# A change to a kernel

A Trainium2 kernel in raw Bass. Each change is traced through the code before it is run; then its result is given, and at the end why.

## The inputs

From the reference program:

~~~python
kernel_name = 'mk_metaformer_d4_conv_nhwc128_r4_2532b5'
~~~

The reference program's inputs, by name, type and shape:

~~~text
x: float32 [1, 128, 128, 32]
L0_conv_ln_in_w: float32 [32]
L0_conv_ln_in_b: float32 [32]
L0_conv_Wga: float32 [32, 32]
L0_conv_bga: float32 [32]
L0_conv_Wla: float32 [32, 32]
L0_conv_bla: float32 [32]
L0_conv_Wgb: float32 [32, 32]
L0_conv_bgb: float32 [32]
L0_conv_Wlb: float32 [32, 32]
L0_conv_blb: float32 [32]
L0_conv_ln_o_w: float32 [32]
L0_conv_ln_o_b: float32 [32]
L0_conv_Wgo: float32 [32, 32]
L0_conv_bgo: float32 [32]
L0_conv_Wlo: float32 [32, 32]
L0_conv_blo: float32 [32]
L0_ffn_gate_w: float32 [16, 32]
L0_ffn_gate_b: float32 [16]
L0_ffn_weight1: float32 [16, 33, 128]
L0_ffn_weight2: float32 [16, 129, 32]
L1_conv_mask: float32 [1, 128, 128]
L1_conv_w_ap: float32 [32, 32]
L1_conv_b_ap: float32 [32]
L1_conv_w_ag: float32 [32, 32]
L1_conv_b_ag: float32 [32]
L1_conv_w_bp: float32 [32, 32]
L1_conv_b_bp: float32 [32]
L1_conv_w_bg: float32 [32, 32]
L1_conv_b_bg: float32 [32]
L1_conv_w_g: float32 [32, 32]
L1_conv_b_g: float32 [32]
L1_conv_w_z: float32 [32, 32]
L1_conv_b_z: float32 [32]
L1_conv_ln_in_w: float32 [32]
L1_conv_ln_in_b: float32 [32]
L1_conv_ln_out_w: float32 [32]
L1_conv_ln_out_b: float32 [32]
L1_ffn_W: float32 [32, 32]
L1_ffn_V: float32 [32, 32]
L1_ffn_gamma: float32 [32]
L1_ffn_beta: float32 [32]
L2_conv_W: float32 [9, 32, 32]
L2_ffn_W: float32 [32, 32]
L2_ffn_V: float32 [32, 32]
L2_ffn_gamma: float32 [32]
L2_ffn_beta: float32 [32]
L3_conv_norm_g: float32 [32]
L3_conv_norm_b: float32 [32]
L3_conv_w1: float32 [32, 64]
L3_conv_b1: float32 [64]
L3_conv_w2: float32 [32, 64]
L3_conv_b2: float32 [64]
L3_conv_wg: float32 [32, 32]
L3_conv_bg: float32 [32]
L3_conv_onorm_g: float32 [32]
L3_conv_onorm_b: float32 [32]
L3_conv_wo: float32 [32, 32]
L3_conv_bo: float32 [32]
L3_ffn_router_w: float32 [32, 8]
L3_ffn_router_b: float32 [8]
L3_ffn_expert_w: float32 [8, 32, 32]
L3_ffn_expert_b: float32 [8, 32]
~~~

## The kernel

This version passes the check below. Parts that the changes do not touch are left out, as marked.

~~~python
from contextlib import ExitStack
import concourse.bass as bass
from concourse import mybir
from concourse.alu_op_type import AluOpType as ALU
F32 = mybir.dt.float32
I32 = mybir.dt.int32
BF16 = mybir.dt.bfloat16
ACT = mybir.ActivationFunctionType
AX = mybir.AxisListType
N = 128
C = 32
G, S = 4, 32
NC = N * C
GC = G * C
BANK = 512
# ... lines 16 to 18 left out
SQ = S // Q
E0, K0, H0 = 16, 8, 128
SEG = N // E0
SEGI = N // SEG
SEGT = SEGI * N
E3 = 8
SLOTS = 4
# ... lines 26 to 32 stand in the diff
NCH = NC // CHUNK
NS = NCH // STREAMS
NCH_N = N // CHUNK
NS_N = NCH_N // STREAMS
STREAM_ORDER = ((0, 1), (1, 0))
ROWCH = N // CHUNK
ROWS_S = ROWCH // STREAMS
GENERAL_ROUNDS = G * NCH - 1
GENERAL_SCANS = ROWCH - 1
# ... lines 42 to 48 stand in the diff
FAR = 1.0e30
FIXED_TOL = 2.0 ** -22
SCAN_TOL = 2.0 * FIXED_TOL
PAR = {}
_at = 0
for _name, _count in (
    [(f"{l}_w", 160) for l in ("L0", "L1", "L3")] + [(f"{l}_wo", 32) for l in ("L0", "L1", "L3")]
    + [(f"{l}_{v}", 1) for l in ("L0", "L1", "L3") for v in ("lnw", "lnb", "low", "lob")]
    + [("gate", E0), ("gate_b", 1), ("conv", TAPS * C)]
    + [(f"{l}_{v}", n) for l in ("R1", "R2") for v, n in (("W", C), ("VT", C), ("gamma", 1), ("beta", 1))]
# ... lines 59 to 72 left out
        self.name, self.s, self.at = name, {}, {}
# ... lines 74 to 80 left out
def build(nc, x_d, par_d, row_d, mask_d, w1_d, w2_d, w2l_d, out_d):
    with ExitStack() as ctx:
        def sb(name, shape, dt=F32):
            return ctx.enter_context(nc.sbuf_tensor(name, shape, dt))
# ... lines 85 to 87 left out
        XC = sb("x_cols", [N, NC])
# ... lines 89 to 91 left out
        AB = sb("ab", [N, 2 * NC])
# ... lines 93 to 95 left out
        TMP = sb("tmp", [N, 2, 2 * BANK])
        par = sb("par", [GC, NPAR])
        row = sb("row", [1, NROW])
        mask = sb("mask", [N, N])
        stats = sb("stats", [N, 4, N])
        moments = sb("moments", [N, Q, SQ * G, 3])
        ident = sb("ident", [N, N])
        d32 = sb("d32", [N, C])
        d16 = sb("d16", [N, E0])
        e16 = sb("e16", [E0, SEG, E0])
# ... lines 106 to 111 stand in the diff
        shift = sb("shift", [N, N])
        eps = sb("eps", [N, 4])
        onesf = sb("onesf", [1, N])
        warm_out = sb("warm_out", [1, 32])
        wp = {l: sb(f"wp_{l}", [GC, 2, 5 * C]) for l in TRIS}
        wo = {l: sb(f"wo_{l}", [GC, 2, GC]) for l in TRIS}
        bo = {l: sb(f"bo_{l}", [N, C]) for l in TRIS}
# ... lines 119 to 122 left out
        gate_cent = sb("gate_cent", [GC, E0])
        fold = sb("fold", [GC, GC])
        gw = sb("gw", [GC, 2, N])
        PSUM = ctx.enter_context(nc.psum_tensor("psum", [N, 8 * BANK], F32))
        def bank(b, cols=BANK, n=1):
            return PSUM[:, b * BANK:b * BANK + (n - 1) * BANK + cols]
        def blocks(t):
            return t[:, 0:NC].rearrange("p (g s c) -> p g s c", g=G, s=S)
        def pcol(name, rows=GC):
            a, n = PAR[name]
            return par[0:rows, a:a + n]
# ... lines 134 to 142 left out
        const_dve = sem("const_dve")
        const_act = sem("const_act")
        X_LOADED = [[(x_in[q * LOADS // Q], 16 * G)] for q in range(Q)]
        families = {
            "norm": "moments:8 std:8 rstd:8 centred:8 z:8",
            "scale": "moments:8 std:8 rstd:8 z:8",
            "turn": "zt_ps:8 zt:8",
            "weights": "w_half:4 w_dve:4 w_pe:1",
            "ones": "one:8",
            "tri": "zt_ps:8 zt:8 proj:32 sig:32 gate:32 lin:32 k_ps:8 k_act:4 k_dve:4 kt_ps:8 kt:8"
                   " o_ps:8 o_sq:8 o_sum:8 o_std:8 o_rstd:8 o_rg:8 o_mul:8 xg:8 xb:8 done:8",
            "turn_x": "ps:8 act:4 dve:4",
            "rec": "w_sum:1 w_cent:1 w_half:2 w_dve:1 w_pe:1 wx_ps:8 wx:8 bn:4 bnc:2 bn_ps:3 std1:1 bnw:5 step_ps:56 step_y0:29 step_y1:29 edge_ps:2"
                   " edge:3 chk:4 chk_ps:1 flag:2 y_ps:8 done:8",
        }
        shared = {}
        def stage(name, kinds, own="", src=None, dst=None, scratch=None, eps=0, e2=0.0):
            L = Stage(name, src, dst, scratch, eps, e2)
            for kind in kinds.split():
                if kind not in shared:
                    shared[kind] = [0, {}]
                    for word in families[kind].split():
                        shared[kind][1][word.split(":")[0]] = sem(f"{kind}_{word.split(':')[0]}")
                before, sems = shared[kind]
                shared[kind][0] += 1
                for word in families[kind].split():
                    key, n = word.split(":")
                    L.s[key], L.at[key] = sems[key], before * int(n)
            for key in own.split():
                L.s[key], L.at[key] = sem(f"{name}_{key}"), 0
# ... lines 173 to 177 left out
        f0 = stage("F0", "scale turn", "w_gate w_dve lg_ps lg_act pad best top neg cand_ps cand fin mk_ps mk sel exp esum tot_ps tot w wt_ps"
                   " wt_act wt_dve pool_ps pl plt_ps plt h_ps h o_ps outm_ps outm y_ps done", src=XC, eps=1, e2=0.0)
        t1 = stage("L1", "norm weights ones tri", src=XC, scratch=XR, eps=0, e2=EPS)
        r1 = stage("R1", "scale turn rec", "g_ps g_y0 g_y1 g_edge_ps g_edge g_turned", src=XC, eps=1, e2=0.0)
        v1 = stage("V1", "turn_x", src=XC, dst=XR)
        sc = stage("SC", "norm turn", "pads w_dve w_pool conv row0 row1 kept size chk chk_ps flag g_conv g_row0 g_row1 g_turned"
                   " y_ps done", src=XR, eps=2, e2=0.0)
        v2 = stage("V2", "turn_x", src=XR, dst=XC)
        r2 = stage("R2", "scale turn rec", "g_ps g_y0 g_y1 g_edge_ps g_edge g_turned", src=XC, eps=1, e2=0.0)
        t3 = stage("L3", "norm weights ones tri", src=XC, scratch=XR, eps=0, e2=EPS)
        f3 = stage("F3", "norm ones turn", "w_dve w_pe rank hot rt_ps top diff sg e_ps e_mul e_half e_last e_quart e_sum done", src=XC, eps=1, e2=0.0)
# ... lines 189 to 193 left out
        t1.ready = [[(f0.s["done"], min(2 * (q % 4) + 2 + SEGI * (q // 4), SEGI // 2))] for q in range(Q)]
        r1.ready = x_chunks(t1)
        v1.ready = x_done(r1)
        sc.ready = [turned(v1)] * Q
        v2.ready = x_done(sc)
        r2.ready = [turned(v2)] * Q
        t3.ready = x_chunks(r2)
        f3.ready = x_chunks(t3)
        for L in (t0, t1, t3, f3):
            L.function = ACT.Sigmoid
        f0.function = ACT.Exp
        f0.outputs_of, r1.outputs_of = t0, t1
        t3.banks_free = x_done(r2)
# ... lines 207 to 219 left out
        def ln_dve_step(dve, L, u):
            X4 = by_block(L.src) if L is sc else blocks(L.src).rearrange("p g s c -> p s g c")
            Z4 = by_block(Z)
            STD, RSTD = ln_parts()
            q, before = u, u - 1
# ... lines 225 to 232 left out
            if 0 <= before < Q:
                r, c = slice(SQ * before, SQ * u), last_channel(L)
                dve.wait_ge(L.s["std"], L.at["std"] + before + 1)
                dve.reciprocal(RSTD[:, before], STD[:, before]).then_inc(L.s["rstd"], 1)
                if "centred" not in L.s:
                    return
                dve.wait_ge(L.s["moments"], L.at["moments"] + before + 1)
# ... lines 240 to 242 left out
        def ln_act_step(act, L, u):
            STD, _ = ln_parts()
# ... lines 245 to 260 left out
        def ln_pool_step(pool, L, u):
            q = u - 1
            if 0 <= q < Q:
# ... lines 264 to 272 left out
                _, RSTD = ln_parts()
                pool.tensor_tensor(Z4[:, r, :, 0:c], values[:, r, :, 0:c],
                                   RSTD[:, q].unsqueeze(3).to_broadcast([N, SQ, G, c]), ALU.mult).then_inc(L.s["z"], 1)
# ... lines 276 to 293 left out
        def turn_pe(pe, L, b, src, ps="zt_ps", act="zt_act", dve="zt_dve"):
# ... lines 295 to 299 left out
        def turn_copy(eng, L, b, dst, done, ps="zt_ps"):
# ... lines 301 to 339 left out
        def consts_dve(dve):
            dve.wait_ge(const_pool, POOL_CONSTS)
            i3 = ident[:, :]
            dve.tensor_reduce(d32[:, :], i3.rearrange("p (g c) -> p c g", g=G), AX.X, ALU.add).then_inc(const_dve, 1)
            dve.tensor_reduce(m4[:, :], i3.rearrange("p (g c) -> p g c", g=G), AX.X, ALU.add).then_inc(const_dve, 1)
            dve.tensor_reduce(d16[:, :], i3.rearrange("p (s e) -> p e s", e=E0), AX.X, ALU.add).then_inc(const_dve, 1)
            dve.tensor_reduce(m8[:, :], i3.rearrange("p (s e) -> p s e", e=E0), AX.X, ALU.add).then_inc(const_dve, 1)
            dve.wait_ge(const_dve, 4)
            g_c = [N, G, C]
            dve.tensor_scalar(cent[:, :].rearrange("p (g c) -> p g c", g=G), m4[:, :].unsqueeze(2).to_broadcast(g_c),
                              -1.0 / C, None, ALU.mult).then_inc(const_dve, 1)
            dve.wait_ge(const_dve, 5)
            dve.tensor_tensor(cent[:, :], cent[:, :], ident[:, :], ALU.add).then_inc(const_dve, 1)
            dve.tensor_scalar(same32[:, :, :], d32[:, :].unsqueeze(1).to_broadcast(g_c), 1.0 / G, None, ALU.mult)\
                .then_inc(const_dve, 1)
            dve.tensor_copy(same16[:, :, :], d16[:, :].unsqueeze(1).to_broadcast([N, SEG, E0])).then_inc(const_dve, 1)
            dve.tensor_copy(e16[:, :, :], d16[0:E0, :].unsqueeze(1).to_broadcast([E0, SEG, E0])).then_inc(const_dve, 1)
            dve.tensor_scalar(fold[:, :].rearrange("p (g c) -> p g c", g=G), m4[:, :].unsqueeze(2).to_broadcast(g_c),
                              d32[:, C - 1:C], -1.0, ALU.mult, ALU.mult).then_inc(const_dve, 1)
# ... lines 359 to 364 stand in the diff
                pe.matmul(out, lnb_at, w0, start=False, stop=False)
            return pe.matmul(out, last[0:1, :, :], b, start=False, stop=True)
        def by_groups(w, k):
            shape = [GC, k, G, C]
            return w.rearrange("p (k c) -> p k c", k=k).unsqueeze(2).to_broadcast(shape), \
                m4[:, :].unsqueeze(1).unsqueeze(3).to_broadcast(shape)
        TRI_W = 4
        def tri_weights1_dve(dve, L):
            l, sm = L.name, L.s["w_half"]
# ... lines 374 to 377 left out
            dve.wait_ge(sm, L.at["w_half"] + 2)
            dve.tensor_tensor(wotmp[l][:, 0:GC].rearrange("p (g c) -> p g c", g=G),
                              wotmp[l][:, GC:].unsqueeze(1).to_broadcast([GC, G, C]),
                              m4[:, :].unsqueeze(2).to_broadcast([GC, G, C]), ALU.mult).then_inc(sm, 1)
        def tri_weights2_dve(dve, L):
            l, sm = L.name, L.s["w_dve"]
            dve.wait_ge(L.s["w_pe"], L.at["w_pe"] + 1)
            dve.wait_ge(const_dve, DVE_CONSTS)
            dve.tensor_tensor(wp[l][:, :, :], bank(L.wbank)[:, 0:5 * C].unsqueeze(1).to_broadcast([GC, 2, 5 * C]),
                              m2[:, :].unsqueeze(2).to_broadcast([GC, 2, 5 * C]), ALU.mult).then_inc(sm, 1)
# ... lines 388 to 390 left out
            if L is t0:
                dve.tensor_copy(gate_cent[:, :], bank(L.wbank)[:, 320:320 + E0]).then_inc(f0.s["w_gate"], 1)
        def tri_weights_pe(pe, L):
            l = L.name
            pe.wait_ge(const_dve, DVE_CONSTS)
            pe.wait_ge(L.s["w_half"], L.at["w_half"] + TRI_W)
            pe.matmul(bank(L.wbank)[:, 160:192], pcol(f"{l}_lob", C).to_broadcast([C, N]), pcol(f"{l}_wo", C),
# ... lines 398 to 400 left out
            if L is t0:
                pe.matmul(bank(L.wbank)[:, 320:320 + E0], cent[:, :], pcol("gate"), start=True, stop=True)
            fold_biases(pe, bank(L.wbank)[:, 0:5 * C], scaled[l][:, :], prow(f"{l}_b"), lnb_at[l][:, :], pcol(f"{l}_w", C))\
                .then_inc(L.s["w_pe"], 1)
# ... lines 405 to 412 left out
        def tri_pe(pe, L):
            l = L.name
            def project(s):
# ... lines 416 to 418 left out
                for h in range(2):
                    rows = slice(h * HALF_ROWS, (h + 1) * HALF_ROWS)
# ... lines 421 to 424 left out
            for b in range(S // 4):
                turn_z_pe(pe, L, b)
                if b == ahead:
                    pe.wait_ge(L.s["w_dve"], L.at["w_dve"] + TRI_W)
# ... lines 429 to 450 left out
            def out_project(b):
# ... lines 452 to 454 left out
                for k in range(4):
                    for h in range(2):
                        rows = slice(h * HALF_ROWS, (h + 1) * HALF_ROWS)
# ... lines 458 to 482 left out
        def tri_act(act, L, after):
            for s in range(S):
                act.wait_ge(L.s["proj"], L.at["proj"] + s + 1)
                act.activation(GATE[:, s * GC:(s + 1) * GC].rearrange("p (h g c) -> p h g c", h=2, g=2),
                               slot(s)[:, :, :, 4 * C:], ACT.Sigmoid).then_inc(L.s["gate"], 1)
                if s >= SLOTS:
                    act.wait_ge(L.s["lin"], L.at["lin"] + s - SLOTS + 1)
                act.activation(SIG[:, s % SLOTS, :].rearrange("p (h g w) -> p h g w", h=2, g=2),
                               slot(s)[:, :, :, 0:2 * C], ACT.Sigmoid).then_inc(L.s["sig"], 1)
# ... lines 492 to 584 left out
        def tri_pool(pool, L, after):
            X4 = blocks(L.src)
            XB = L.scratch
            pool.wait_ge(L.s["w_dve"], L.at["w_dve"] + TRI_W)
# ... lines 589 to 592 left out
            for t in range(TRI_LN + LN_STEPS if after else S // 4 + 4):
                b = t - 3
                if 0 <= b < S // 4:
                    pool.wait_ge(L.s["o_rstd"], L.at["o_rstd"] + b + 1)
                    g = GATE[:, b * BANK:(b + 1) * BANK].rearrange("p (n c) -> p n c", c=C)
                    pool.tensor_tensor(g, g, stats[:, 3, 16 * b:16 * b + 16].unsqueeze(2).to_broadcast([N, 16, C]),
                                       ALU.mult).then_inc(L.s["o_rg"], 1)
                b = t - 4
                if 0 <= b < S // 4:
                    pool.wait_ge(L.s["o_mul"], L.at["o_mul"] + b + 1)
                    pool.tensor_tensor(X4[:, :, 4 * b:4 * b + 4, :].rearrange("p g s c -> p s g c"),
                                       XB[:, b * BANK:(b + 1) * BANK].rearrange("p (s g c) -> p s g c", s=4, g=G),
                                       TMP[:, b % 2, 0:BANK].rearrange("p (s g c) -> p s g c", s=4, g=G), ALU.add)\
# ... lines 606 to 621 left out
                src = bank(b % 4).rearrange("p (c n) -> p c n", c=4)
                if odd:
                    eng.tensor_copy(dst[:, 4 * b:4 * b + 4, :], src).then_inc(V.s["dve"], 1)
                else:
                    eng.activation(dst[:, 4 * b:4 * b + 4, :], src, ACT.Copy).then_inc(V.s["act"], 1)
        LOG = AB[:, 0:SEGT + K0]
        REPL = AB[:, SEGT + K0:2 * (SEGT + K0)]
# ... lines 629 to 635 stand in the diff
        small = sb("small", [N, 16])
        pool32 = sb("pool32", [N, C])
        pool_g = sb("pool_g", [N, G, C])
        w1 = sb("w1", [GC, E0 // G, H0])
        w1_bias = sb("w1_bias", [E0, H0])
        w2 = sb("w2", [H0, E0, C])
        w2l = sb("w2l", [C, E0])
        hid = sb("hid", [N, E0])
        pooled = sb("pooled", [GC, E0 // G, G])
        o2 = sb("o2", [C, SEG, E0])
        outm = sb("outm", [N, SEG, C])
        def f0_weights_dve(dve):
            v = gw[:, :, :].rearrange("p q (b r e) -> p q b r e", b=G, r=2)
            dve.wait_ge(f0.s["w_gate"], f0.at["w_gate"] + 1)
            for q in range(2):
                dve.tensor_tensor(v[:, q, :, q, :], gate_cent[:, :].unsqueeze(1).to_broadcast([GC, G, E0]),
                                  m4[:, :].unsqueeze(2).to_broadcast([GC, G, E0]), ALU.mult).then_inc(f0.s["w_dve"], 1)
        def f0_pe(pe):
            L = f0
            pe.wait_ge(L.s["w_dve"], L.at["w_dve"] + 2)
# ... lines 656 to 661 left out
                    pe.wait_ge(L.s["zt"], L.at["zt"] + b + 1)
                    m = pe.matmul(bank(AS_FREED[r]), gw[:, q, :], ZT[:, 4 * b:4 * b + 4, :], start=(q == 0), stop=(q == 1))
                    if q == 1:
                        m.then_inc(L.s["lg_ps"], 1)
            tri_weights_pe(pe, t1)
            pe.wait_ge(L.s["top"], L.at["top"] + 1)
            for s in range(SEG):
# ... lines 669 to 685 stand in the diff
                if b >= 2:
                    pe.wait_ge(L.s["wt_dve" if b % 2 else "wt_act"], L.at["wt_dve" if b % 2 else "wt_act"] + b // 2)
                for k in range(4):
                    i = 4 * b + k
                    m = pe.transpose(bank(2 + b % 2)[:, k * N:(k + 1) * N], WGT[:, i * N:(i + 1) * N], ident[:, :])
                m.then_inc(L.s["wt_ps"], 1)
                if b == 1:
                    pe.wait_ge(L.s["esum"], L.at["esum"] + 1)
                    pe.matmul(bank(6)[:, 256:257], same16[:, :, :], small[:, 4:5], start=True, stop=True)\
# ... lines 695 to 697 left out
            pool_rows(SEGI // 4 - 1).then_inc(L.s["pool_ps"], 1)
            pe.wait_ge(L.s["pl"], L.at["pl"] + 4)
            pe.matmul(bank(6)[:, 264:264 + E0], pool_g[:, :, :], d16[:, :], start=True, stop=True).then_inc(L.s["plt_ps"], 1)
            pe.wait_ge(par_in, PAR_LOADS)
            pe.matmul(bank(2, E0), w1_bias[:, :], ident[0:E0, 0:E0], start=True, stop=False)
            pe.wait_ge(L.s["plt"], L.at["plt"] + 1)
            for k in range(E0 // G):
                m = pe.matmul(bank(2)[:, k * G:(k + 1) * G], w1[:, k, :], pooled[:, k, :],
                              start=False, stop=(k == E0 // G - 1))
            m.then_inc(L.s["h_ps"], 1)
            pe.wait_ge(L.s["h"], L.at["h"] + 1)
            for e in range(E0):
# ... lines 710 to 714 left out
            for V, count in ((t1, TRI_W), (t3, TRI_W), (f3, 2), (r1, 1), (r2, 1)):
                pe.wait_ge(V.s["w_dve"], V.at["w_dve"] + count)
            for b in range(SEGI // 2):
                if b >= 4:
                    pe.wait_ge(L.s["done"], L.at["done"] + b - 3)
                for k in range(2):
                    i = 2 * b + k
                    m = pe.matmul(bank(2 + b % 4)[:, k * SEG * C:(k + 1) * SEG * C], WGT[:, i * N:(i + 1) * N],
                                  outm[:, :, :], start=True, stop=True)
                m.then_inc(L.s["y_ps"], 1)
        def f0_act(act):
            L = f0
            for b in range(4):
                act.wait_ge(L.s["lg_ps"], L.at["lg_ps"] + b + 1)
                act.activation(LOG[:, b * BANK:(b + 1) * BANK], bank(AS_FREED[b]), ACT.Identity, bias=pcol("gate_b"))\
                    .then_inc(L.s["lg_act"], 1)
            act.wait_ge(L.s["neg"], L.at["neg"] + 1)
            act.activation(PROB, LOG[:, 0:SEGT], ACT.Exp, bias=small[:, 0:1], accum_out=small[:, 1:2])\
                .then_inc(L.s["exp"], 1)
            act.wait_ge(L.s["mk"], L.at["mk"] + 2)
            act.activation(small[:, 3:4], small[:, 6:7], ACT.Exp, bias=top[:, 0, 0:1], scale=-1.0)\
                .then_inc(L.s["exp"], 1)
            warm_table(act, ACT.Gelu)
            for b in range(0, SEGI // 4, 2):
                act.wait_ge(L.s["wt_ps"], L.at["wt_ps"] + b + 1)
                act.activation(WT[:, 4 * b:4 * b + 4, :], bank(2 + b % 2), ACT.Copy).then_inc(L.s["wt_act"], 1)
            act.wait_ge(L.s["h_ps"], L.at["h_ps"] + 1)
            act.activation(hid[:, :], bank(2, E0), ACT.Gelu).then_inc(L.s["h"], 1)
# ... lines 743 to 745 left out
        def f0_dve(dve):
            L = f0
            for b in range(4):
                dve.wait_ge(L.s["lg_act"], L.at["lg_act"] + b + 1)
# ... lines 750 to 753 left out
            dve.tensor_scalar(small[:, 0:1], top[:, 0, 0:1], -1.0, None, ALU.mult).then_inc(L.s["neg"], 1)
            dve.wait_ge(L.s["pad"], L.at["pad"] + 1)
            dve.wait_ge(L.s["cand_ps"], L.at["cand_ps"] + 1)
            nk = SEG * K0
            dve.tensor_copy(cand[:, 0, 0:nk], bank(6)[0:E0, 0:nk]).then_inc(L.s["cand"], 1)
# ... lines 759 to 767 left out
            seg = TMP[:, 1, 0:nk].rearrange("p (s k) -> p s k", s=SEG)
            dve.tensor_tensor(seg, bank(7, nk).rearrange("p (s k) -> p s k", s=SEG),
                              m8[:, :].unsqueeze(2).to_broadcast([N, SEG, K0]), ALU.mult).then_inc(L.s["mk"], 1)
            dve.tensor_copy(small[:, 6:7], bank(7)[:, nk:nk + 1]).then_inc(L.s["mk"], 1)
            dve.wait_ge(L.s["mk"], L.at["mk"] + 1)
            dve.tensor_reduce(top[:, 1, :], seg.rearrange("p s k -> p k s"), AX.X, ALU.add).then_inc(L.s["sel"], 1)
            dve.wait_ge(L.s["sel"], L.at["sel"] + 1)
            dve.tensor_tensor(top[:, 2, :], top[:, 1, :], top[:, 0, :], ALU.mult).then_inc(L.s["sel"], 1)
            dve.tensor_scalar(top[:, 3, :], top[:, 1, :], -1.0, FAR, ALU.add, ALU.mult).then_inc(L.s["sel"], 1)
            dve.wait_ge(L.s["sel"], L.at["sel"] + 3)
            dve.tensor_tensor(top[:, 4, :], top[:, 2, :], top[:, 3, :], ALU.add).then_inc(L.s["sel"], 1)
# ... lines 779 to 783 left out
            for b in range(SEGI // 4):
                cols = slice(b * BANK, (b + 1) * BANK)
# ... lines 786 to 788 left out
            dve.tensor_tensor(small[:, 4:5], small[:, 1:2], small[:, 3:4], ALU.mult).then_inc(L.s["esum"], 1)
            for b in range(1, SEGI // 4, 2):
                dve.wait_ge(L.s["wt_ps"], L.at["wt_ps"] + b + 1)
                dve.tensor_copy(WT[:, 4 * b:4 * b + 4, :], bank(2 + b % 2)).then_inc(L.s["wt_dve"], 1)
                if b == 1:
                    dve.wait_ge(L.s["tot_ps"], L.at["tot_ps"] + 1)
                    dve.reciprocal(small[:, 2:3], bank(6)[:, 256:257]).then_inc(L.s["tot"], 1)
                    dve.wait_ge(L.s["tot"], L.at["tot"] + 1)
                    dve.tensor_tensor(small[:, 5:6], small[:, 2:3], small[:, 3:4], ALU.mult).then_inc(L.s["tot"], 1)
                    later_weights_dve(dve)
# ... lines 799 to 807 stand in the diff
            dve.tensor_reduce(small[:, 7:8], pool32[:, :], AX.X, ALU.add).then_inc(L.s["pl"], 1)
            dve.wait_ge(L.s["pl"], L.at["pl"] + 3)
            dve.tensor_scalar(pool_g[:, :, :], pool32[:, :].unsqueeze(1).to_broadcast([N, G, C]), float(C), small[:, 7:8],
                              ALU.mult, ALU.subtract).then_inc(L.s["pl"], 1)
            dve.wait_ge(L.s["plt_ps"], L.at["plt_ps"] + 1)
            dve.scalar_tensor_tensor(out=pooled[:, :, :],
                                     in0=bank(6)[:, 264:264 + E0].rearrange("p (k r) -> p k r", r=G), scalar=1.0 / C,
                                     in1=m4[:, :].unsqueeze(1).to_broadcast([GC, E0 // G, G]), op0=ALU.mult, op1=ALU.mult)\
                .then_inc(L.s["plt"], 1)
            dve.wait_ge(L.s["o_ps"], L.at["o_ps"] + 1)
            dve.tensor_tensor(o2[:, :, :], bank(6)[0:C, 320:320 + E0].unsqueeze(1).to_broadcast([C, SEG, E0]),
                              w2l[:, :].unsqueeze(1).to_broadcast([C, SEG, E0]), ALU.add).then_inc(L.s["plt"], 1)
            dve.wait_ge(L.s["outm_ps"], L.at["outm_ps"] + 1)
            dve.scalar_tensor_tensor(out=outm[:, :, :], in0=bank(6)[:, 352:352 + C].unsqueeze(1).to_broadcast([N, SEG, C]),
                                     scalar=small[:, 5:6], in1=own, op0=ALU.mult, op1=ALU.mult)\
                .then_inc(L.s["outm"], 1)
            xi = XC[:, :].rearrange("p (s i c) -> p i s c", s=SEG, i=SEGI)
            for b in range(SEGI // 2):
                dve.wait_ge(L.s["y_ps"], L.at["y_ps"] + b + 1)
                for k in range(2):
                    x = xi[:, 2 * b + k]
                    i = dve.tensor_tensor(x, x, bank(2 + b % 4)[:, k * SEG * C:(k + 1) * SEG * C]
                                          .rearrange("p (s c) -> p s c", s=SEG), ALU.add)
# ... lines 831 to 833 left out
            for u in range(SEGI // 4, LN_STEPS):
                ln_dve_step(dve, t1, u)
        Y = AB[:, 0:(N + 1) * S].rearrange("p (n s) -> p n s", s=S)
        inner = Y[:, CHUNK:N:CHUNK, :]
# ... lines 838 to 845 left out
        w_cent = sb("w_cent", [GC, C + 1])
        rec_w = {}
        for L in (r1, r2):
            rec_w[L.name] = {k: sb(f"{L.name}_{k}", [GC, GC]) for k in ("wbd", "wraw", "vt")}
            rec_w[L.name] |= {"wbn": wbn, "wbnt": wbnt}
        def rec_weights1_dve(dve, L):
            W, w = rec_w[L.name], pcol(f"{L.name}_W")
            g_c = [GC, G, C]
            groups = m4[:, :].unsqueeze(2).to_broadcast(g_c)
            dve.tensor_reduce(w_cent[:, 0:1], w, AX.X, ALU.add).then_inc(L.s["w_sum"], 1)
            dve.tensor_tensor(W["vt"][:, :].rearrange("p (g c) -> p g c", g=G),
                              pcol(f"{L.name}_VT").unsqueeze(1).to_broadcast(g_c), groups, ALU.mult).then_inc(L.s["w_half"], 1)
            dve.wait_ge(L.s["w_sum"], L.at["w_sum"] + 1)
            dve.tensor_scalar(w_cent[:, 1:], w, float(C), w_cent[:, 0:1], ALU.mult, ALU.subtract).then_inc(L.s["w_cent"], 1)
            dve.wait_ge(L.s["w_cent"], L.at["w_cent"] + 1)
            dve.scalar_tensor_tensor(out=W["wbd"][:, :].rearrange("p (g c) -> p g c", g=G),
                                     in0=w_cent[:, 1:].unsqueeze(1).to_broadcast(g_c), scalar=1.0 / C, in1=groups,
                                     op0=ALU.mult, op1=ALU.mult).then_inc(L.s["w_half"], 1)
        def rec_weights2_dve(dve, L):
            dve.wait_ge(L.s["w_pe"], L.at["w_pe"] + 1)
            dve.tensor_copy(rec_w[L.name]["wraw"][:, :], bank(L.wbank)[:, L.wcol:L.wcol + GC]).then_inc(L.s["w_dve"], 1)
        def rec_weights_pe(pe, L):
            pe.wait_ge(L.s["w_half"], L.at["w_half"] + 2)
            pe.transpose(bank(L.wbank)[:, L.wcol:L.wcol + GC], rec_w[L.name]["wbd"][:, :], ident[:, :])\
                .then_inc(L.s["w_pe"], 1)
        ZTIME = ZT[:, :, :].rearrange("p s f -> p (s f)").rearrange("p (n s) -> p n s", s=S)
        def chunks(t, off, h):
            return t[:, bass.ds(off + h * NS_N * CHUNK, NS_N, CHUNK), :]
        def rec_step(pe, L, off, k, h):
            W, o = rec_w[L.name], bank(2 * h + k, NS)
            return (pe.matmul(o, W["wbnt"][:, :], chunks(ZTIME, off, h), start=True, stop=False),
                    lambda: pe.matmul(o, W["vt"][:, :], chunks(Y, off, h), start=False, stop=True))
        def rec_pe(pe, L):
            W = rec_w[L.name]
            def turn_y(b):
                for s in range(4 * b, 4 * b + 4):
                    m = pe.transpose(bank(4 + b % 4)[:, s % 4 * N:(s % 4 + 1) * N], Y[:, 1:, s], ident[:, :])
                return m
            pe.wait_ge(L.s["w_dve"], L.at["w_dve"] + 1)
            for b in range(-1, 8):
# ... lines 886 to 891 left out
                if b >= 6:
                    pe.wait_ge(L.s["wx"], L.at["wx"] + b - 5)
                pe.matmul(bank(AS_FREED[b % 6]), W["wraw"][:, :], ZTIME[:, :, 4 * b:4 * b + 4], start=True, stop=True)\
                    .then_inc(L.s["wx_ps"], 1)
            same = same32[:, :, :]
            pe.wait_ge(L.s["bn"], L.at["bn"] + 1)
            pe.matmul(bank(6)[:, 0:1], same, mv[:, 0:1], start=True, stop=True).then_inc(L.s["bn_ps"], 1)
            pe.wait_ge(L.s["bn"], L.at["bn"] + 4)
            pe.matmul(bank(7)[:, 0:1], same, mv[:, 4:5], start=True, stop=True).then_inc(L.s["bn_ps"], 1)
            pe.wait_ge(L.s["bnw"], L.at["bnw"] + 4)
            pe.transpose(bank(6)[:, 0:GC], W["wbn"][:, :], ident[:, :]).then_inc(L.s["bn_ps"], 1)
            pe.wait_ge(L.s["bnw"], L.at["bnw"] + 5)
            for r, (first, steps, before) in enumerate(ROUNDS):
                for k in range(steps):
                    for n, h in enumerate(STREAM_ORDER[r]):
                        _, recur = rec_step(pe, L, first + k, k % 2, h)
                        if r == 1 and k == n == 0:
                            for each in range(STREAMS):
                                pe.wait_ge(L.s[f"step_y{each}"], L.at[f"step_y{each}"] + before + 1)
                            pe.matmul(bank(4, 1), shift[:, :], Y[:, N, S - 1:], start=True, stop=True)\
                                .then_inc(L.s["edge_ps"], 1)
                        if r == 1 and k == 0 and h == 0:
                            pe.wait_ge(L.s["edge"], L.at["edge"] + 2)
                        pe.wait_ge(L.s[f"step_y{h}"], L.at[f"step_y{h}"] + before + k + 1)
                        recur().then_inc(L.s["step_ps"], 1)
            for h in range(STREAMS):
                pe.wait_ge(L.s[f"step_y{h}"], L.at[f"step_y{h}"] + STEPS + 1)
            pe.matmul(bank(0, 1), shift[:, :], Y[:, N, S - 1:], start=True, stop=True).then_inc(L.s["edge_ps"], 1)
# ... lines 920 to 927 left out
            with pe.If(differs != 0):
                with pe.Fori(0, GENERAL_ROUNDS) as r:
                    for h in range(STREAMS):
                        pe.wait_ge(L.s[f"g_y{h}"], r * CHUNK + (L.at[f"g_y{h}"] + 1))
                    pe.matmul(bank(4, 1), shift[:, :], Y[:, N, S - 1:], start=True, stop=True)\
                        .then_inc(L.s["g_edge_ps"], 1)
                    with pe.Fori(0, CHUNK // 2) as pair:
                        for k in range(2):
                            for h in range(STREAMS):
                                if k == h == 0:
                                    pe.wait_ge(L.s["g_edge"], r * 2 + (L.at["g_edge"] + 2))
                                _, recur = rec_step(pe, L, pair * 2 + k, k, h)
                                pe.wait_ge(L.s[f"g_y{h}"], r * CHUNK + pair * 2 + (L.at[f"g_y{h}"] + k + 1))
                                recur().then_inc(L.s["g_ps"], 1)
                for h in range(STREAMS):
                    pe.wait_ge(L.s[f"g_y{h}"], L.at[f"g_y{h}"] + GENERAL_ROUNDS * CHUNK + 1)
# ... lines 944 to 949 left out
        def rec_act(act, L):
            act.wait_ge(L.s["bnc"], L.at["bnc"] + 1)
            act.activation(mv[:, 6:7], mv[:, 5:6], ACT.Sqrt, bias=eps[:, 1:2]).then_inc(L.s["std1"], 1)
            warm_table(act, ACT.Sigmoid)
            act.wait_ge(L.s["bnw"], L.at["bnw"] + 3)
            bias = mv[:, 9:10]
            for r, (first, steps, before) in enumerate(ROUNDS):
                for k in range(steps):
                    for n, h in enumerate(STREAM_ORDER[r]):
                        act.wait_ge(L.s["step_ps"], L.at["step_ps"] + 2 * (before + k) + n + 1)
                        if r == 1 and k == steps - 1 and n == 0:
                            act.wait_ge(L.s["edge"], L.at["edge"] + 3)
                        act.activation(chunks(Y, first + k + 1, h), bank(2 * h + k % 2, NS), ACT.Sigmoid,
                                       bias=bias).then_inc(L.s[f"step_y{h}"], 1)
            act.wait_ge(L.s["flag"], L.at["flag"] + 2)
            differs = act.value_load(flag_i[0:1, 0:1], min_val=0, max_val=1)
            with act.If(differs != 0):
                with act.Fori(0, GENERAL_ROUNDS) as r:
                    with act.Fori(0, CHUNK // 2) as pair:
                        for k in range(2):
                            for h in range(STREAMS):
                                act.wait_ge(L.s["g_ps"], r * (2 * CHUNK) + pair * 4 + (L.at["g_ps"] + 2 * k + h + 1))
                                act.activation(chunks(Y, pair * 2 + (k + 1), h), bank(2 * h + k, NS), ACT.Sigmoid,
                                               bias=bias).then_inc(L.s[f"g_y{h}"], 1)
# ... lines 974 to 980 stand in the diff
            dve.wait_ge(L.s["flag"], L.at["flag"] + 1)
            dve.tensor_scalar(flag_i[:, :], flag_f[:, :], bound, None, ALU.is_gt).then_inc(L.s["flag"], 1)
        def rec_dve(dve, L, after):
            W = rec_w[L.name]
            for b in range(8):
                dve.wait_ge(L.s["wx_ps"], L.at["wx_ps"] + b + 1)
                dve.bn_stats(bns[:, b, :], bank(AS_FREED[b % 6])).then_inc(L.s["wx"], 1)
            dve.wait_ge(L.s["wx"], L.at["wx"] + 8)
            dve.bn_aggr(mv[:, 0:2], bns[:, :, :].rearrange("p b k -> p (b k)")).then_inc(L.s["bn"], 1)
            dve.wait_ge(L.s["bn_ps"], L.at["bn_ps"] + 1)
            dve.wait_ge(L.s["bn"], L.at["bn"] + 1)
            dve.tensor_tensor(mv[:, 2:3], mv[:, 0:1], bank(6, 1), ALU.subtract).then_inc(L.s["bn"], 1)
            dve.wait_ge(L.s["bn"], L.at["bn"] + 2)
            dve.tensor_tensor(mv[:, 3:4], mv[:, 2:3], mv[:, 2:3], ALU.mult).then_inc(L.s["bn"], 1)
            dve.wait_ge(L.s["bn"], L.at["bn"] + 3)
            dve.tensor_tensor(mv[:, 4:5], mv[:, 3:4], mv[:, 1:2], ALU.add).then_inc(L.s["bn"], 1)
            dve.wait_ge(L.s["bn_ps"], L.at["bn_ps"] + 2)
            dve.tensor_copy(mv[:, 5:6], bank(7, 1)).then_inc(L.s["bnc"], 1)
            dve.wait_ge(L.s["std1"], L.at["std1"] + 1)
            dve.reciprocal(mv[:, 7:8], mv[:, 6:7]).then_inc(L.s["bnw"], 1)
            dve.wait_ge(L.s["bnw"], L.at["bnw"] + 1)
            dve.tensor_tensor(mv[:, 8:9], mv[:, 7:8], pcol(f"{L.name}_gamma"), ALU.mult).then_inc(L.s["bnw"], 1)
            dve.wait_ge(L.s["bnw"], L.at["bnw"] + 2)
            dve.tensor_tensor(mv[:, 11:12], bank(6, 1), mv[:, 8:9], ALU.mult).then_inc(L.s["bnc"], 1)
            dve.wait_ge(L.s["bnc"], L.at["bnc"] + 2)
            dve.tensor_tensor(mv[:, 9:10], pcol(f"{L.name}_beta"), mv[:, 11:12], ALU.subtract).then_inc(L.s["bnw"], 1)
            dve.tensor_scalar(W["wbn"][:, :], W["wbd"][:, :], mv[:, 8:9], None, ALU.mult).then_inc(L.s["bnw"], 1)
            dve.wait_ge(L.s["bn_ps"], L.at["bn_ps"] + 3)
            dve.tensor_copy(W["wbnt"][:, :], bank(6, GC)).then_inc(L.s["bnw"], 1)
            dve.wait_ge(L.s["edge_ps"], L.at["edge_ps"] + 1)
            dve.tensor_copy(Y[:, 0, 0:1], bank(4, 1)).then_inc(L.s["edge"], 1)
            dve.tensor_copy(Y[:, 0, 1:], Y[:, N, 0:S - 1]).then_inc(L.s["edge"], 1)
            dve.tensor_copy(old[:, :, :], inner).then_inc(L.s["edge"], 1)
            for h in range(STREAMS):
                dve.wait_ge(L.s[f"step_y{h}"], L.at[f"step_y{h}"] + STEPS + 1)
            dve.wait_ge(L.s["edge"], L.at["edge"] + 3)
            dve.tensor_tensor(moved[:, 1:, :], inner, old[:, :, :], ALU.subtract).then_inc(L.s["chk"], 1)
            dve.tensor_tensor(moved[:, 0, 1:], Y[:, N, 0:S - 1], Y[:, 0, 1:], ALU.subtract).then_inc(L.s["chk"], 1)
            dve.wait_ge(L.s["edge_ps"], L.at["edge_ps"] + 2)
            dve.tensor_tensor(moved[:, 0, 0:1], bank(0, 1), Y[:, 0, 0:1], ALU.subtract).then_inc(L.s["chk"], 1)
            dve.wait_ge(L.s["chk"], L.at["chk"] + 3)
            dve.tensor_reduce(mv[:, 10:11], moved[:, :, :].rearrange("p b s -> p (b s)"), AX.X, ALU.max,
# ... lines 1023 to 1028 left out
            with dve.If(differs != 0):
                with dve.Fori(0, GENERAL_ROUNDS) as r:
                    dve.wait_ge(L.s["g_edge_ps"], L.at["g_edge_ps"] + r + 1)
                    dve.tensor_copy(Y[:, 0, 0:1], bank(4, 1)).then_inc(L.s["g_edge"], 1)
                    dve.tensor_copy(Y[:, 0, 1:], Y[:, N, 0:S - 1]).then_inc(L.s["g_edge"], 1)
# ... lines 1034 to 1051 left out
        def scan_weights_pool(pool):
            pool.memset(toep[:, :, :, :], 0.0).then_inc(sc.s["w_dve"], 1)
            pool.wait_ge(sc.s["w_dve"], sc.at["w_dve"] + 1)
# ... lines 1055 to 1076 left out
        def scan_pe(pe):
# ... lines 1078 to 1090 left out
            for r, (first, steps, before) in enumerate(ROUNDS):
                if r >= 1:
                    for h in range(STREAMS):
                        pe.wait_ge(L.s[f"row{h}"], L.at[f"row{h}"] + before + 1)
                    pe.wait_ge(L.s["kept"], L.at["kept"] + 1)
                for k in range(steps):
                    for h in range(STREAMS):
                        pe.wait_ge(L.s[f"row{h}"], L.at[f"row{h}"] + before + k + 1)
                        step(first + k, h).then_inc(L.s["conv"], 1)
            for h in range(STREAMS):
                pe.wait_ge(L.s[f"row{h}"], L.at[f"row{h}"] + STEPS + 1)
# ... lines 1102 to 1111 left out
            with pe.If(differs != 0):
                with pe.Fori(0, GENERAL_SCANS) as r:
                    with pe.Fori(0, CHUNK // 2) as pair:
                        for k in range(2):
                            for h in range(STREAMS):
                                if k == h == 0:
                                    pe.wait_ge(L.s["g_row1"], r * CHUNK + (L.at["g_row1"] + 1))
                                pe.wait_ge(L.s[f"g_row{h}"], r * CHUNK + pair * 2 + (L.at[f"g_row{h}"] + k + 1))
                                step(pair * 2 + k, h).then_inc(L.s["g_conv"], 1)
                for h in range(STREAMS):
                    pe.wait_ge(L.s[f"g_row{h}"], L.at[f"g_row{h}"] + GENERAL_SCANS * CHUNK + 1)
# ... lines 1123 to 1128 left out
        def scan_dve(dve):
# ... lines 1130 to 1138 left out
            for r, (first, steps, before) in enumerate(ROUNDS):
                if r >= 1:
                    dve.wait_ge(L.s["row0"], L.at["row0"] + before + 1)
                    dve.wait_ge(L.s["row1"], L.at["row1"] + before + 1)
                    dve.tensor_copy(kept, ends).then_inc(L.s["kept"], 1)
                    dve.wait_ge(L.s["kept"], L.at["kept"] + 1)
                for k in range(steps):
                    for h in range(STREAMS):
                        dve.wait_ge(L.s["conv"], L.at["conv"] + 2 * (before + k) + h + 1)
                        row_step(first + k, h).then_inc(L.s[f"row{h}"], 1)
# ... lines 1149 to 1154 left out
            dve.wait_ge(L.s["row0"], L.at["row0"] + STEPS + 1)
            dve.wait_ge(L.s["row1"], L.at["row1"] + STEPS + 1)
# ... lines 1157 to 1159 left out
            dve.tensor_reduce(mv[:, 10:11], differ, AX.X, ALU.max, apply_absolute_value=True).then_inc(L.s["chk"], 1)
# ... lines 1161 to 1165 left out
            with dve.If(differs != 0):
                with dve.Fori(0, GENERAL_SCANS) as r:
                    with dve.Fori(0, CHUNK // 2) as pair:
                        for k in range(2):
                            for h in range(STREAMS):
                                dve.wait_ge(L.s["g_conv"], r * (2 * CHUNK) + pair * 4 + (L.at["g_conv"] + 2 * k + h + 1))
                                row_step(pair * 2 + k, h).then_inc(L.s[f"g_row{h}"], 1)
                dve.wait_ge(L.s["g_turned"], L.at["g_turned"] + 1)
            for b in range(NB // 4):
                dve.wait_ge(L.s["y_ps"], L.at["y_ps"] + b + 1)
                x = XR[:, b * BANK:(b + 1) * BANK]
                dve.tensor_tensor(x, x, bank(4 + b % 4), ALU.add).then_inc(L.s["done"], 1)
# ... lines 1178 to 1201 left out
        def f3_weights_dve(dve):
            L = f3
            dve.wait_ge(L.s["w_pe"], L.at["w_pe"] + 1)
            src = bank(L.wbank)
            dve.tensor_tensor(wr[:, :, :], src[:, 0:E3].unsqueeze(1).to_broadcast([GC, G, E3]),
                              m4[:, :].unsqueeze(2).to_broadcast([GC, G, E3]), ALU.mult).then_inc(L.s["w_dve"], 1)
            dve.tensor_tensor(we[:, :, :], src[:, E3:F3_COLS].unsqueeze(1).to_broadcast([GC, 2, E3 * C]),
                              m2[:, :].unsqueeze(2).to_broadcast([GC, 2, E3 * C]), ALU.mult).then_inc(L.s["w_dve"], 1)
        def f3_weights_pe(pe):
            a, b = PAR["router"][0], ROW["router_b"][0]
            fold_biases(pe, bank(f3.wbank)[:, 0:F3_COLS], par[:, a:a + F3_COLS], row[0:1, b:b + F3_COLS])\
                .then_inc(f3.s["w_pe"], 1)
        def f3_pe(pe):
            L = f3
            pe.wait_ge(L.s["w_dve"], L.at["w_dve"] + 2)
# ... lines 1217 to 1232 left out
            def expert(s):
                if s >= 2:
                    pe.wait_ge(L.s["e_mul"], L.at["e_mul"] + s - 1)
                if s % 2:
                    for q in range(2):
                        for h in range(2):
                            rows = slice(h * HALF_ROWS, (h + 1) * HALF_ROWS)
                            m = pe.matmul(bank(4 + h)[:, q * E3 * C:(q + 1) * E3 * C], ZT[rows, s, :], we[rows, q, :],
                                          start=True, stop=True)
                else:
                    for g in range(G):
                        rows = slice(g * C, (g + 1) * C)
# ... lines 1245 to 1268 left out
        def f3_act(act):
            L = f3
            act.wait_ge(L.s["diff"], L.at["diff"] + 1)
            act.activation(W1S, DIF, ACT.Sigmoid).then_inc(L.s["sg"], 1)
            act.activation(W2S, DIF, ACT.Sigmoid, scale=-1.0).then_inc(L.s["sg"], 1)
        def f3_dve(dve):
# ... lines 1275 to 1295 left out
            then(dve.scalar_tensor_tensor(out=RT[2], in0=RT[1], scalar=-FAR, in1=LOGITS, op0=ALU.mult, op1=ALU.add))
# ... lines 1297 to 1300 left out
            then(dve.tensor_tensor(RT[4], RT[5], RT[3], ALU.add))
            wts = RT[4].rearrange("p (s g) e -> p s e g", g=G)
            def weigh(s):
# ... lines 1304 to 1306 left out
                dve.tensor_tensor(WEIGHED[:, s % 4, :].rearrange("p (e g c) -> p e g c", e=E3, g=G), f3_out(s),
                                  wts[:, s].unsqueeze(3).to_broadcast([N, E3, G, C]), ALU.mult).then_inc(L.s["e_mul"], 1)
            def add_pair(j):
                dve.wait_ge(L.s["e_sum"], L.at["e_sum"] + j + 1)
                dve.tensor_tensor(pair_x(j), pair_x(j), bank(6 + j % 2, 2 * GC).rearrange("p (s g c) -> p s g c", s=2, g=G),
                                  ALU.add).then_inc(L.s["done"], 1)
# ... lines 1313 to 1325 left out
        def half_sum(eng, s, done="e_half"):
            halves = WEIGHED[:, s % 4, :].rearrange("p (a e f) -> p a e f", a=2, f=GC)
            eng.tensor_tensor(HALVES[:, s // 2 % 4, :, s % 2, :], halves[:, 0], halves[:, 1], ALU.add)\
                .then_inc(f3.s[done], 1)
        def quarter_sum(eng, j, done="e_quart"):
            halves = HALVES[:, j % 4, :, 1, :]
            eng.tensor_tensor(halves[:, 0:2], halves[:, 0:2], halves[:, 2:4], ALU.add).then_inc(f3.s[done], 1)
        def f3_pool(pool):
            L = f3
            pool.wait_ge(L.s["sg"], L.at["sg"] + 1)
            pool.tensor_tensor(RT[5], RT[1], W1S.unsqueeze(2).to_broadcast([N, N, E3]), ALU.mult).then_inc(L.s["hot"], 1)
# ... lines 1337 to 1339 left out
                    pool.wait_ge(L.s["e_sum"], L.at["e_sum"] + s // 2 - 3)
                half_sum(pool, s)
                if s % 2:
                    pool.wait_ge(L.s["e_half"], L.at["e_half"] + s + 1)
                    quarter_sum(pool, s // 2)
        for L, b, col in ((t0, 2, 0), (t1, 0, 0), (t3, 1, 0), (f3, 4, 0), (r1, 5, 0), (r2, 5, GC)):
            L.wbank, L.wcol = b, col
# ... lines 1347 to 1354 stand in the diff
            f3_weights_dve(dve)
            rec_weights2_dve(dve, r1)
            rec_weights2_dve(dve, r2)
        block = ctx.enter_context(nc.Block())
        @block.sync
        def _(sp):
            XC4, D4 = blocks(XC), x_d.rearrange("(g s) j c -> j g s c", g=G)
            for q in range(LOADS):
# ... lines 1363 to 1365 left out
                r = slice(q * S // LOADS, (q + 1) * S // LOADS)
# ... lines 1367 to 1369 left out
            for r in range(G):
                sp.dma_start(w1[r * C:(r + 1) * C, :, :], w1_d[0:C, r:E0:G, :]).then_inc(par_in, 16)
# ... lines 1372 to 1381 left out
        def _(pool):
# ... lines 1383 to 1389 left out
            tri_pool(pool, t1, r1)
            rec_pool(pool, r1)
            ln_pool(pool, sc)
            scan_pool(pool)
            ln_pool(pool, r2)
            rec_pool(pool, r2)
# ... lines 1396 to 1399 left out
        def _(act):
# ... lines 1401 to 1415 left out
        def _(dve):
# ... lines 1417 to 1437 left out
        def _(pe):
# ... lines 1439 to 1450 left out
def packed(inputs, np):
    def col(a, rows=N):
# ... lines 1453 to 1471 left out
    rows = [i[L0 + n] for n in ("bga", "bgb", "bla", "blb", "bgo")]
# ... lines 1473 to 1499 left out
~~~

## The check

Each version is built for the chip and then run in the instruction-level simulator with its race detector on. The run must end, and the outputs must be finite and agree with the reference within bounds. A version can fail by a data race, a semaphore race, a deadlock, NaN or inf, wrong values, a read of memory that it has not written, or a refusal by the build. The simulator fills memory that was never written with NaN and refuses most reads of bytes that still belong to an earlier tile.

## Change 1, to the kernel above

~~~diff
--- before.py
+++ after.py
@@ -26,7 +26,7 @@
 HALF_ROWS = G * C // 2
 TAPS = 9
 CHUNK = 16
-WARM = 12
+WARM = 11
 ROUNDS = ((CHUNK - WARM, WARM, 0), (0, CHUNK, WARM))
 STEPS = WARM + CHUNK
 STREAMS = 2
@@ -42,7 +42,7 @@
 EPS, EPS_C = 1e-5, 1e-6
 TRIS = ("L0", "L1", "L3")
 POOL_CONSTS = 11
-DVE_CONSTS = 12
+DVE_CONSTS = 13
 PAR_FIRST = 16 * 2
 PAR_LOADS = 16 * (3 + G + 1)
 SCAN_COPIES = 36
@@ -106,6 +106,7 @@
         m4 = sb("m4", [N, G])
         m2 = sb("m2", [N, 2])
         m8 = sb("m8", [N, SEG])
+        odd_even = sb("odd_even", [N, 2])
         cent = sb("cent", [GC, GC])
         same32 = sb("same32", [N, G, C])
         same16 = sb("same16", [N, SEG, E0])
@@ -359,6 +360,8 @@
             dve.wait_ge(const_dve, 10)
             dve.tensor_tensor(fold[:, :], fold[:, :], ident[:, :], ALU.add).then_inc(const_dve, 1)
             dve.tensor_tensor(m2[:, :], m4[:, 0:2], m4[:, 2:4], ALU.add).then_inc(const_dve, 1)
+            dve.tensor_reduce(odd_even[:, :], m8[:, :].rearrange("p (q r) -> p r q", r=2), AX.X, ALU.add)\
+                .then_inc(const_dve, 1)
         def fold_biases(pe, out, w, b, lnb_at=None, w0=None):
             pe.matmul(out, fold[:, :], w, start=True, stop=False)
             if lnb_at is not None:
@@ -629,7 +632,7 @@
         PROB = SQR[:, 0:SEGT]
         WGT = SQR[:, SEGT:2 * SEGT]
         WT = GATE[:, 0:SEGI * N].rearrange("p (i f) -> p i f", i=SEGI)
-        PM = TMP[:, 0, 0:SEG * C].rearrange("p (s c) -> p s c", s=SEG)
+        PM = TMP[:, 0, 0:2 * C].rearrange("p (r c) -> p r c", r=2)
         best = sb("best", [N, 4 * K0])
         top = sb("top", [N, 6, K0])
         cand = sb("cand", [E0, 4, SEG * K0 + 1])
@@ -669,17 +672,22 @@
                 m = pe.matmul(bank(6)[0:E0, s * K0:(s + 1) * K0], ident[:, s * E0:(s + 1) * E0], top[:, 0, :],
                               start=True, stop=True)
             m.then_inc(L.s["cand_ps"], 1)
+            pe.wait_ge(L.s["lg_act"], L.at["lg_act"] + 4)
+            rec_weights_pe(pe, r1)
+            rec_weights_pe(pe, r2)
             pe.wait_ge(L.s["fin"], L.at["fin"] + 4)
             pe.matmul(bank(7)[:, 0:SEG * K0 + 1], e16[:, :, :], cand[:, 3, :], start=True, stop=True)\
                 .then_inc(L.s["mk_ps"], 1)
-            pe.wait_ge(L.s["lg_act"], L.at["lg_act"] + 4)
             later_weights_pe(pe)
             zi = Z[:, :].rearrange("p (r i g c) -> p i g r c", r=2, i=SEGI, g=G)
             def pool_rows(b):
                 name = "wt_dve" if b % 2 else "wt_act"
                 pe.wait_ge(L.s[name], L.at[name] + b // 2 + 1)
                 for i in range(4 * b, 4 * b + 4):
-                    m = pe.matmul(bank(7)[:, 128:128 + SEG * C], WT[:, i, :], zi[:, i], start=(i == 0), stop=(i == SEGI - 1))
+                    for q in range(SEG // 2):
+                        rows = slice(q * 2 * E0, (q + 1) * 2 * E0)
+                        m = pe.matmul(bank(7)[rows, 128:128 + 2 * C], WT[:, i, rows], zi[:, i, q],
+                                      start=(i == 0), stop=(i == SEGI - 1))
                 return m
             for b in range(SEGI // 4):
                 pe.wait_ge(L.s["w"], L.at["w"] + b + 1)
@@ -799,9 +807,9 @@
             dve.wait_ge(L.s["pool_ps"], L.at["pool_ps"] + 1)
             own = m8[:, :].unsqueeze(2).to_broadcast([N, SEG, C])
             dve.wait_ge(L.s["tot"], L.at["tot"] + 2)
-            dve.scalar_tensor_tensor(out=PM, in0=bank(7)[:, 128:128 + SEG * C].rearrange("p (s c) -> p s c", s=SEG),
-                                     scalar=small[:, 5:6], in1=own, op0=ALU.mult, op1=ALU.mult)\
-                .then_inc(L.s["pl"], 1)
+            dve.scalar_tensor_tensor(out=PM, in0=bank(7)[:, 128:128 + 2 * C].rearrange("p (r c) -> p r c", r=2),
+                                     scalar=small[:, 5:6], in1=odd_even[:, :].unsqueeze(2).to_broadcast([N, 2, C]),
+                                     op0=ALU.mult, op1=ALU.mult).then_inc(L.s["pl"], 1)
             dve.wait_ge(L.s["pl"], L.at["pl"] + 1)
             dve.tensor_reduce(pool32[:, :], PM.rearrange("p s c -> p c s"), AX.X, ALU.add).then_inc(L.s["pl"], 1)
             dve.wait_ge(L.s["pl"], L.at["pl"] + 2)
@@ -974,7 +982,7 @@
         def rec_pool(pool, L):
             pool.wait_ge(L.s["z"], L.at["z"] + Q)
             for h in range(STREAMS):
-                pool.memset(chunks(Y, CHUNK - WARM, h), 0.0).then_inc(L.s[f"step_y{h}"], 1)
+                pool.memset(chunks(Y, CHUNK - WARM, h), 0.5).then_inc(L.s[f"step_y{h}"], 1)
         def set_flag(dve, L, differences, bound):
             dve.wait_ge(L.s["chk_ps"], L.at["chk_ps"] + 1)
             dve.tensor_reduce(flag_f[:, :], differences, AX.X, ALU.max).then_inc(L.s["flag"], 1)
@@ -1347,8 +1355,6 @@
         def later_weights_pe(pe):
             tri_weights_pe(pe, t3)
             f3_weights_pe(pe)
-            rec_weights_pe(pe, r1)
-            rec_weights_pe(pe, r2)
         def later_weights_dve(dve):
             tri_weights2_dve(dve, t1)
             tri_weights2_dve(dve, t3)
~~~

### Trace

1. The diff, hunk by hunk.
 - `WARM` 12 to 11: `ROUNDS` becomes ((5, 11, 0), (0, 16, 11)), `STEPS` 27. It reaches `rec_pe`, `rec_act`, `rec_dve`, the scan, and `step_ps`, `step_y0`, `step_y1`.
 - `DVE_CONSTS` 12 to 13, a new buffer `odd_even` [128, 2], and a new DVE reduction of `m8` that increments `const_dve`.
 - `PM` shrinks from [N, 8, 32] to [N, 2, 32] in `TMP`.
 - In `f0_pe` both `rec_weights_pe` calls and the `lg_act` wait move ahead of the `fin` wait. `pool_rows` splits into four 32-partition matmuls in bank 7, columns 128 to 191.
 - The `PM` computation reads 64 columns and masks by `odd_even`.
 - The memset of `chunks(Y, CHUNK - WARM, h)` writes 0.5 instead of 0.0.
 - `later_weights_pe` loses the two rec calls.

2. Constants. Increments of `const_dve`: four reductions make 4, `cent` 5, its add 6, `same32` 7, `same16` 8, `e16` 9, `fold` 10, its add 11, `m2` 12, `odd_even` 13. `DVE_CONSTS` = 13 agrees. The reduction reads `m8`, finished before `dve.wait_ge(const_dve, 4)` passes. `tri_weights2_dve` waits on `DVE_CONSTS` on the same engine; `later_weights_dve(dve)` runs it for t1 before the `PM` instruction, so `odd_even` is complete when read.

3. Does the pooled product still mean the same? `Z` columns run (r i g c) with r=2, i=16, g=4, c=32. Row n = 32g + 16r + i, so the segment is 2g + r. The output rows 32q to 32q+31 are segments 2q and 2q+1, with 16 experts each. `zi[:, i, q]` is [128, 2, 32], segments 2q and 2q+1. For partition p of segment 2q+r only column block r is its own. `odd_even[p, r]` sums `m8[p, 2q+r]` over q, which is 1 exactly when the parity is r. The masked sum over two blocks gives the old result.

4. Accumulation flags in that product: four groups are open together in bank 7. Are bits cleared across groups? For q=0 the rows are 0..31, q=1 32..63, and so on, each its own quadrant. The Trainium skill's PSUM page says that `first_mm` clears the bank only on quadrants the output touches, so the groups are independent. Column tiles at output starts 0/32/64/96 are legal. The mask result `bank(7)` columns 0..64 was consumed before the pooled weights existed, as before. This place is sound.

5. The moved rec transposes write bank 5, columns 0..127 and 128..255. The first four `AS_FREED` banks are read by ACT for `LOG`; `pe.wait_ge(L.s["lg_act"], L.at["lg_act"] + 4)` now stands before them and covers those reads. They also wait on `w_half` from `rec_weights1_dve`. Where the DVE calls it is in lines left out; if it sits after the `mk_ps` wait there would be a cycle, but no printed line shows that. It stays open.

6. `WARM` in the recurrence, bank use. `rec_step(pe, L, first + k, k % 2, h)` writes `bank(2 * h + k % 2, NS)`. Its first matmul, with `start=True`, is issued inside `rec_step`, before the waits; `recur()` follows after them. Steady state, k=5: the first matmul goes to bank 2h+1, last read by ACT at k=3. At k=4 PE passed `step_y{h} >= 0 + 4 + 1` = 5, which is the memset plus activations k=0..3. So that reader is done. Reuse is safe because banks alternate.

7. The seam between rounds. With 12 warm steps the last was k=11 in the odd bank, and round 1 k=0 took the even bank. Now the last warm step is k=10, in the even bank, and round 1 k=0 also has k % 2 = 0. Does a wait stand between?
 PE order:
 - round 0, k=10, h=0: first matmul to bank 0, wait `step_y0 >= 11`, recur increments `step_ps` to 21.
 - round 0, k=10, h=1: first matmul to bank 2, wait `step_y1 >= 11`, recur increments `step_ps` to 22.
 - round 1, k=0, n=0, h=1 (`STREAM_ORDER[1]` is (1, 0)): `rec_step` at once issues `pe.matmul(o, W["wbnt"]..., start=True, stop=False)` with o = bank 2.
 - only then come the waits `step_y{each} >= 12`.
 ACT order: for k=10, h=1 it waits `step_ps >= 2*10 + 1 + 1` = 22, then reads bank 2 and increments `step_y1` to 12.
 The PE's last wait on `step_y1` before the new write was 11, satisfied by the k=9 activation. Nothing makes the write of bank 2 wait for the k=10 read. Write and read touch the same bytes, on two engines, unordered. For h=0, bank 0, the waits for `step_y{each} >= 12` of the n=0 trip do precede the write, so only stream 1 is exposed.

8. Does any other line close it? ACT's start is ordered after recur of k=10, but the PE continues in its stream with no semaphore. The next PE instruction is the overwriting matmul itself, so overlap is the ordinary schedule. The PSUM page also names a TensorE write beside a ScalarE read in one bank and quadrant as a collision.

9. Semaphore bases. The "rec" family still says `step_ps:56 step_y0:29 step_y1:29`. R1 now makes 2*27 = 54 and 1 + 27 = 28. For R2 `L.at["step_y0"]` = 29, so PE waits for 29 + 0 + 0 + 1 = 30. Available: 28 from R1 plus one memset of R2 = 29. The next increment needs ACT, which waits `step_ps >= 57` and so needs PE. R2 stalls for ever. The printed table does not follow `WARM`. This is a second, certain fault, reached a whole stage later.

10. Remaining places. The initial 0.5 memset covers `chunks(Y, 5, h)`, the four starts per stream that round 0 reads; finite. `rec_dve` waits `STEPS + 1` = 28 in R1, matched. ACT's edge wait at r=1, k=15 is unaffected. The scan uses `own` row semaphores with base 0, and its counts follow `ROUNDS`; its bank choice in `step` is left out.

11. Weighing. F0's rewrites hold on the printed lines, apart from the unseen position of `rec_weights1_dve`. In R1 the odd warm count puts two successive steps in one bank, and the PE overwrites bank 2 while ACT still has to read it; this is met first. The stall in R2 from stale bases would follow. The forecast is a data race on PSUM bank 2 in R1, with the deadlock as runner-up.

Verdict before the run: it fails with a data race (chance of passing: 2 in 100).

### Result

The version failed with a data race.

~~~text
PsumBankConflict: PSUM bank conflict (core 0): Activation READ(psum) and the earlier PE WRITE(psum) both use PSUM bank 2, partitions 0-31, and nothing orders them: the earlier instruction is PE instruction #760 and engine Activation is only synchronized with PE instructions through #759.
Prior Instruction I-5171 :  PE Matmult out=[dt.float32@psum_set+1024:[[4096, 128], [1, 128]]] in=[dt.float32@z_t_set+2048:[[4096, 128], [512, 4], [1, 32]], dt.float32@wbnt_set:[[128, 128], [1, 128]]] start_tensor_calc=True stop_tensor_calc=False tile_size=(128, 128) tile_position=(0, 0) 
Current Instruction I-1289 : ACT Activation wait:S[rec_step_ps]>=22 out=[dt.float32@ab_set+2560:[[8192, 128], [512, 4], [1, 32]]] in=[dt.float32@psum_set+1024:[[4096, 128], [1, 128]], dt.float32@mv_set+9:[[12, 128], [1, 1]], 1, 0] func=ActivationFunctionType.Sigmoid  update:S[rec_step_y1]++1
~~~

## Trying a fix

Step 7 found this: PE #760 overwrites bank 2 at round 1, while Activation's `rec_step_ps` >= 22 read remains unordered. Bank parity must follow `before + k` on both engines. Step 9's stale bases also need mending: two streams over 27 steps give 54, and each `step_y` makes 28.

~~~diff
--- before.py
+++ after.py
@@ -154,5 +154,5 @@
                    " o_ps:8 o_sq:8 o_sum:8 o_std:8 o_rstd:8 o_rg:8 o_mul:8 xg:8 xb:8 done:8",
             "turn_x": "ps:8 act:4 dve:4",
-            "rec": "w_sum:1 w_cent:1 w_half:2 w_dve:1 w_pe:1 wx_ps:8 wx:8 bn:4 bnc:2 bn_ps:3 std1:1 bnw:5 step_ps:56 step_y0:29 step_y1:29 edge_ps:2"
+            "rec": "w_sum:1 w_cent:1 w_half:2 w_dve:1 w_pe:1 wx_ps:8 wx:8 bn:4 bnc:2 bn_ps:3 std1:1 bnw:5 step_ps:54 step_y0:28 step_y1:28 edge_ps:2"
                    " edge:3 chk:4 chk_ps:1 flag:2 y_ps:8 done:8",
         }
@@ -913,5 +913,5 @@
                 for k in range(steps):
                     for n, h in enumerate(STREAM_ORDER[r]):
-                        _, recur = rec_step(pe, L, first + k, k % 2, h)
+                        _, recur = rec_step(pe, L, first + k, (before + k) % 2, h)
                         if r == 1 and k == n == 0:
                             for each in range(STREAMS):
@@ -968,5 +968,5 @@
                         if r == 1 and k == steps - 1 and n == 0:
                             act.wait_ge(L.s["edge"], L.at["edge"] + 3)
-                        act.activation(chunks(Y, first + k + 1, h), bank(2 * h + k % 2, NS), ACT.Sigmoid,
+                        act.activation(chunks(Y, first + k + 1, h), bank(2 * h + (before + k) % 2, NS), ACT.Sigmoid,
                                        bias=bias).then_inc(L.s[f"step_y{h}"], 1)
             act.wait_ge(L.s["flag"], L.at["flag"] + 2)
~~~

Round 1 now starts in banks 3 and 1. Their last readers, the k=9 activations, are covered by the waits for 11. The last step uses banks 0 and 2, and the final edge product waits for both streams at 28. R2's bases now equal R1's increments. The remaining risk lies in left-out scan lines, which may assume an even warm count, and in numerical agreement after 11 warm steps, though the general branches should catch a miss. Chance of passing: 87 in 100.

The patched version passed the check.

The pass, in the simulator and not on a chip, bears out the parity rule and the three edited lines together; it did not test the base counts alone. The parity by `before + k` is one cure and not the only one: a PE wait for `step_y1` at 12 ahead of the first matmul of round 1 would order the same pair. The patch cures the fault, adds no wait and keeps the eleven warm steps and all of the change. It gives up nothing. The "rec" counts remain literals, right for `STEPS` 27 only, so deriving them from `STEPS` would mend that place.

## Why change 1 failed

A bank that another engine reads may be rewritten only after a wait or a barrier that covers its last reader in the quadrants written. The step's own wait does not serve here, since the first matmul of a step is issued inside `rec_step`, ahead of that wait. At `WARM = 11` the last warm step and the first step of round 1 both use bank 2 for stream 1; the PE has waited for `step_y1` only up to 11, while the read of the last warm step raises it to 12. At `WARM = 12` the last warm step took the odd bank, which protected the same lines. A chip can be harmed: the matmul can overwrite sums not yet read, and the PSUM page of the Trainium skill gives a TensorE write beside a ScalarE read in one bank and quadrant as an error with wrong data.

The trace in hindsight. Step 7 decided it, and the message shows the pair that it named. Step 9's second fault recounts correctly, but that stall was never run: the patched version mends the bases together with the banks. Step 5 left the place of `rec_weights1_dve` open, on left-out lines; the patched version keeps the moved transposes and passes, so no cycle arises there in the simulator. Step 10 left the scan's bank choice unseen; the patched version passes with it.

To carry over. When a step count changes in a loop that alternates PSUM banks by a counter restarting each round, check the parity across the seam against the last wait before the first matmul, and check every semaphore base written as a literal from the old count.
